# A change to a kernel

A Trainium2 kernel in raw Bass. Each change is traced through the code before it is run; then its result is given, and at the end why.

## The inputs

From the reference program:

~~~python
kernel_name = 'mk_lm_tower_d1_tok_ids768_r4_048b5e'
~~~

The reference program's inputs, by name, type and shape:

~~~text
x: int32 [32, 256]
L0_tok_scale: float32 [1]
L0_attn_W_qkv: float32 [192, 576]
L0_attn_W_proj: float32 [192, 192]
L0_attn_b_proj: float32 [192]
L0_attn_gamma: float32 [192]
L0_attn_beta: float32 [192]
L0_attn_random_features: float32 [64, 16]
L0_ffn_gamma_in: float32 [192]
L0_ffn_slots1: float32 [8, 16, 192]
L0_ffn_gamma2: float32 [8, 192]
L0_ffn_w_slot2: float32 [8, 192, 768]
L0_ffn_w1: float32 [8, 4, 192, 1024]
L0_ffn_b1: float32 [8, 4, 1024]
L0_ffn_w2: float32 [8, 4, 512, 192]
L0_ffn_b2: float32 [8, 4, 192]
~~~

## The kernel

This version passes the check below. Parts that the changes do not touch are left out, as marked.

~~~python
import concourse.bass as bass
from concourse import mybir
from contextlib import ExitStack
import numpy as np
F32 = mybir.dt.float32
F32R = mybir.dt.float32r
I32 = mybir.dt.int32
ALU = mybir.AluOpType
ACT = mybir.ActivationFunctionType
AX = mybir.AxisListType
NB, S, D = 32, 256, 192
F = D // 2
P = 128
GQ = S // 64
# ... lines 15 to 19 left out
NE, NS, E2 = 8, 16, 4
M2 = NS // E2
HID = 512
NHC = HID // P
# ... lines 24 to 26 left out
CB = 4
CT = CB * NT
# ... lines 29 to 55 left out
def passed(eng, sem, index, step=1, apart=False):
    if isinstance(index, int) and index < 0:
        return
    if apart and not isinstance(index, int):
        eng.wait_ge(sem, step)
    eng.wait_ge(sem, index * step + step)
def build(nc, x, consts, rows, tok_scale, W_qkv, W_proj, b_proj, gamma, beta, rf, gamma_in, slots1,
# ... lines 63 to 68 left out
    yn_d = nc.dram_tensor("yn_d", (NB, NE, NS, GQ, D), F32).ap()
    o2_d = nc.dram_tensor("o2_d", (NB, NE, NS, GQ, D), F32).ap()
# ... lines 71 to 98 left out
def encode(nc, ctx, sem, sb, bank, g):
# ... lines 100 to 105 left out
    tmp = sb("tmp", [NB, S])
    one = sb("one", [NB, S])
    cum = sb("cum", [NB, 3, S])
    perm = sb("perm", [NB, 3, S])
    small = sb("small", [NB, 4])
    tabs = sb("tabs", [P, 3, NB * NT])
    wraw = [sb(f"wraw{i}", [F, 3 * D]) for i in range(2)]
    ones = sb("ones", [F, F + 1])
    rfn = sb("rfn", [M, DH])
    rfr = sb("rfr", [M, HC, DH])
    sl = sb("sl", [P, D])
    sq1 = sb("sq1", [P, D])
    phn = sb("phn", [P, D])
    r1 = sb("r1", [P, 4])
    cb = sb("cb", [P, CB, S])
    kk = sb("kk", [P, 3, CT])
    kp = sb("kept", [P, CT])
    junk = sb("junk", [P, CT, S])
    cnt = sb("cnt", [P, CT])
    psc = sb("psc", [P, CT])
    ang = sb("ang", [P, CT, F])
    nr = sb("nr", [P, CT, F])
    nr2 = sb("nr2", [P, CT, F])
    rd = sb("rd", [P, CT, F])
    rd2 = sb("rd2", [P, CT, F])
    rd3 = sb("rd3", [P, CT, F])
    sn = sb("sn", [P, CT, F])
    he = sb("he", [P, CT, HX])
    hsq = sb("hsq", [P, CT, F])
    st = sb("st", [P, 8, CT])
    et = sb("et", [P, CT, F + 1])
    etT = sb("etT", [F + 1, CB, 2, P])
    s_x, s_c, s_w, s_half = sem("p0_x"), sem("p0_const"), sem("p0_weights"), sem("p0_half")
    s_cum, s_rank_d = sem("p0_ranks"), sem("p0_rank_stored")
    s_pe = sem("p0_products")
    s_ones, s_rfr = sem("p0_ones"), sem("p0_rfr")
    s_ssq, s_pw, s_phn = sem("p0_ssq"), sem("p0_pow"), sem("p0_phn")
    chain = sem("p0_dve_chain")
    s_cb, s_pos, s_ang = sem("enc_cb"), sem("enc_position"), sem("enc_angle")
    s_red, s_sin_in, s_sin = sem("enc_reduce"), sem("enc_reduced"), sem("enc_sin")
    s_he, s_hsq = sem("enc_he"), sem("enc_squares")
    s_var, s_ve, s_rs, s_mr = sem("enc_var"), sem("enc_ve"), sem("enc_rstd"), sem("enc_mr")
# ... lines 148 to 163 stand in the diff
        sp.dma_start(row[:, :, :], g["rows"]).then_inc(s_x, 16)
        sp.dma_start(small[:, 0:1], g["tok_scale"].partition_broadcast(NB)).then_inc(s_x, 16)
        sp.dma_start(cst[:, :], g["consts"]).then_inc(s_c, 16)
        for i in range(2):
            sp.dma_start(wraw[i][:, :], g["W_qkv"][i * F:(i + 1) * F, :]).then_inc(s_w, 16)
            sp.dma_start(wp[i][0:F, :], g["W_proj"][i * F:(i + 1) * F, :]).then_inc(s_w, 16)
        sp.dma_start(wp[1][F:F + 1, :], g["b_proj"].unsqueeze(0)).then_inc(s_w, 16)
        sp.dma_start(rfn[:, :], g["rf"]).then_inc(s_w, 16)
        sp.dma_start(sl[:, :], g["slots1"].rearrange("e s d -> (e s) d")).then_inc(s_w, 16)
        for dst, src in ((g["gam"], "gamma"), (g["bet"], "beta"), (g["gin"], "gamma_in")):
            sp.dma_start(dst[:, :], g[src].partition_broadcast(P)).then_inc(s_w, 16)
        for e in range(NE):
            sp.dma_start(g["g2r"][e * NS:(e + 1) * NS, :],
                         g["gamma2"][e].partition_broadcast(NS)).then_inc(s_w, 16)
        sp.wait_ge(s_cum, 1)
        sp.dma_start(g["rank_d"], cum[:, 0, :]).then_inc(s_rank_d, 16)
        sp.wait_ge(s_rank_d, 16)
        def head(i):
            passed(sp, s_pos, 3 * i - 2, apart=True)
            sp.dma_start(cb[:, :, :], g["rank_d"][bass.ts(i, CB), :].partition_broadcast(P)).then_inc(s_cb, 16)
        def tail(i):
            passed(sp, s_mr, i, apart=True)
            sp.dma_start(g["enc_d"].rearrange("(n c) p t f -> n p c t f", c=CB)[i],
                         he[:, :, :].rearrange("p (c t) f -> p c t f", t=NT)).then_inc(s_std, 16)
# ... lines 188 to 194 stand in the diff
    def _(dve):
        v = nc.vector
        links = [0]
        def link(ins):
            links[0] += 1
            ins.then_inc(chain, 1)
            dve.wait_ge(chain, links[0])
        v.memset(half[:, :], -0.5).then_inc(s_half, 1)
        v.memset(one[:, :], 1.0)
        v.memset(ones[:, :], 1.0).then_inc(s_ones, 1)
        dve.wait_ge(s_x, 48)
        link(v.tensor_copy(xf[:, :], xi[:, :]))
        link(v.tensor_scalar(tmp[:, :], xf[:, :], 0.0, None, ALU.not_equal))
        link(v.scalar_tensor_tensor(keep[:, :], xf[:, :], 1.0, tmp[:, :], ALU.not_equal, ALU.mult))
        link(v.scalar_tensor_tensor(tmp[:, :], xf[:, :], 2.0, keep[:, :], ALU.not_equal, ALU.mult))
        link(v.tensor_tensor(xf[:, :], tmp[:, :], row[:, 0, :], ALU.mult))
        link(v.reduce_max(small[:, 1:2], xf[:, :], AX.X))
        link(v.tensor_scalar(small[:, 2:3], small[:, 1:2], -1.0, 1e-6, ALU.add, ALU.add))
        link(v.reciprocal(small[:, 3:4], small[:, 2:3]))
        link(v.tensor_tensor(small[:, 1:2], small[:, 3:4], small[:, 0:1], ALU.mult))
        link(v.tensor_tensor(keep[:, :], tmp[:, :], row[:, 1, :], ALU.mult))
        link(v.tensor_tensor(xf[:, :], tmp[:, :], keep[:, :], ALU.subtract))
        v.tensor_tensor_scan(cum[:, 0, :], one[:, :], tmp[:, :], 0.0, ALU.mult, ALU.add).then_inc(s_cum, 1)
        v.tensor_tensor_scan(cum[:, 1, :], one[:, :], keep[:, :], 0.0, ALU.mult, ALU.add)
        link(v.tensor_tensor_scan(cum[:, 2, :], one[:, :], xf[:, :], 0.0, ALU.mult, ALU.add))
        for r in range(2):
            v.tensor_copy(perm[:, 0, :].rearrange("b (j r) -> b r j", r=2)[:, r, :],
                          cum[:, 1 + r, :].rearrange("b (j r) -> b r j", r=2)[:, r, :])
        v.tensor_copy(perm[:, 1, :], tmp[:, :])
        link(v.tensor_scalar(perm[:, 2, :], one[:, :], small[:, 1:2], None, ALU.mult))
        dve.wait_ge(s_pe, 1)
        v.tensor_copy(tabs[:, :, :].rearrange("p a (b t) -> p a t b", t=NT)[:, :, 0, :],
                      bank[0][:, 0:3 * NT * NB].rearrange("p (a t b) -> p a t b", a=3, t=NT)[:, :, 0, :])
        link(v.tensor_copy(tabs[:, :, :].rearrange("p a (b t) -> p a t b", t=NT)[:, :, 1, :],
                           bank[0][:, 0:3 * NT * NB].rearrange("p (a t b) -> p a t b", a=3, t=NT)[:, :, 1, :]))
        v.memset(r1[:, :], 0.0)
        dve.wait_ge(s_w, 16 * 18)
        dve.wait_ge(s_c, 16)
        for i in range(2):
            v.tensor_copy(wv[i][0:F, :], wraw[i][:, 2 * D:3 * D])
            for r in range(2):
                v.tensor_copy(wqk[i][0:F, :, r, :], wraw[i][:, 0:2 * D].rearrange("p (c n) -> p c n", c=2 * NC_))
# ... lines 237 to 254 left out
        def step(i, tail):
            passed(dve, s_pos, 3 * i - 2)
            passed(dve, s_pos, 3 * i - 1)
            v.tensor_scalar(kk[:, :, :], tabs[:, :, bass.ts(i, CT)], 1.0, None, ALU.mult).then_inc(s_pos, 1)
            passed(dve, s_pos, 3 * i)
            dve.wait_ge(s_cb, 16 * i + 16)
            for t in range(CT):
                ins = v.tensor_scalar(junk[:, t, :], cb[:, t // NT, :], kk[:, 0, t:t + 1], 0.0, ALU.is_lt, ALU.add,
                                      accum_out=cnt[:, t:t + 1])
            ins.then_inc(s_pos, 1)
            passed(dve, s_pos, 3 * i + 1)
            passed(dve, s_ang, i - 1)
            v.tensor_tensor(psc[:, :], cnt[:, :], kk[:, 2, :], ALU.mult).then_inc(s_pos, 1)
            if tail:
                stats(i - 1)
            passed(dve, s_he, i - 1)
            v.tensor_scalar(kp[:, :], kk[:, 1, :], 1.0, None, ALU.mult).then_inc(s_red, 1)
            passed(dve, s_ang, i)
            v.tensor_scalar(nr[:, :, :], ang[:, :, :], float(1.0 / TWO_PI), ROUND, ALU.mult, ALU.add).then_inc(s_red, 1)
            passed(dve, s_red, 5 * i + 1)
            v.tensor_scalar(nr2[:, :, :], nr[:, :, :], -ROUND, None, ALU.add).then_inc(s_red, 1)
            passed(dve, s_red, 5 * i + 2)
            v.scalar_tensor_tensor(rd[:, :, :], nr2[:, :, :], -PI_HI, ang[:, :, :], ALU.mult, ALU.add).then_inc(s_red, 1)
            passed(dve, s_red, 5 * i + 3)
            v.scalar_tensor_tensor(rd2[:, :, :], nr2[:, :, :], -PI_LO, rd[:, :, :], ALU.mult, ALU.add).then_inc(s_red, 1)
            passed(dve, s_red, 5 * i + 4)
            passed(dve, s_sin, i - 1)
            v.tensor_scalar(rd3[:, :, :], rd2[:, :, :], PI_MAX, -PI_MAX, ALU.min, ALU.max).then_inc(s_sin_in, 1)
# ... lines 283 to 297 left out
        step(0, False)
        step(1, True)
        with dve.Fori(2, NB // CB, 1) as i:
            step(i, True)
        stats(NB // CB - 1)
    @block.scalar
    def _(act):
# ... lines 305 to 328 left out
        def step(i):
            squares(i - 1)
            angles(i)
            sines(i)
            turned(i - 1)
# ... lines 334 to 336 left out
        step(1)
        with act.Fori(2, NB // CB, 1) as i:
            step(i)
        squares(NB // CB - 1)
        turned(NB // CB - 1)
    @block.gpsimd
    def _(pool):
# ... lines 344 to 363 left out
        def step(i):
            scaled(i - 1)
            kept(i)
        kept(0)
        step(1)
        with pool.Fori(2, NB // CB, 1) as i:
            step(i)
        scaled(NB // CB - 1)
    @block.tensor
    def _(pe):
# ... lines 374 to 401 left out
        with pe.Fori(1, NB // CB, 1) as i:
            chunk(i)
def attend(nc, ctx, sem, sb, bank, g):
# ... lines 405 to 407 left out
    two = range(2)
# ... lines 409 to 468 left out
    def pipeline(eng, iteration, last):
# ... lines 470 to 477 left out
        with eng.Fori(3, NB // 2, 1) as a:
# ... lines 479 to 483 left out
    def _(sp):
        def iteration(a, u, n, step):
            if step[0]:
                passed(sp, v_mm, n - 2, apart=True)
                passed(sp, prep2, n - 2, apart=True)
                sp.dma_start(encT[u][:, :], g["encT_d"][n]).then_inc(s_ld[u], 16)
                sp.dma_start(enc[u][:, :, :], g["enc_d"][n]).then_inc(s_ld[u], 16)
            if step[3]:
                l, v = n - 3, 1 - u
                passed(sp, e_c, l, apart=True)
                sp.dma_start(g["h2_d"][l], h2[v][:, :, :]).then_inc(s_h2[v], 16)
                passed(sp, c_ev, l, apart=True)
                sp.dma_start(g["combT_d"][l], cT[v][:, :]).then_inc(s_h2[v], 16)
                passed(sp, sl_y, l, apart=True)
# ... lines 498 to 503 left out
    def _(pe):
        mm, tr = nc.tensor.matmul, nc.tensor.transpose
        pe.wait_ge(s_init, 2)
        def iteration(a, u, n, step):
# ... lines 508 to 605 left out
            A, B, C = step
# ... lines 607 to 642 left out
    def _(dve):
# ... lines 644 to 648 left out
        def iteration(a, u, n, step):
# ... lines 650 to 677 left out
            def y_():
# ... lines 679 to 686 left out
                passed(dve, y_bs, m, apart=True)
# ... lines 688 to 705 left out
            def f2_():
# ... lines 707 to 710 left out
                passed(dve, h_bs, m, apart=True)
# ... lines 712 to 758 left out
            A, B, C, E = step
# ... lines 760 to 790 left out
    def _(act):
        f = nc.scalar.activation
        def iteration(a, u, n, step):
# ... lines 794 to 833 left out
            A, B, C = step
# ... lines 835 to 859 left out
    def _(pool):
        p = nc.gpsimd
        def iteration(a, u, n, step):
# ... lines 863 to 871 left out
                p.tensor_tensor(xs[:, :, :], hh[u][:, :, :], enc[u][:, :, F:F + 1].to_broadcast([P, NT, D]),
                                ALU.mult).then_inc(prep1, 1)
                p.tensor_tensor(hb[u][:, :, :], hh[u][:, :, :], bet[:, :].unsqueeze(1).to_broadcast([P, NT, D]), ALU.add)
                passed(pool, prep1, n)
                p.tensor_tensor(xh[u][:, :, :], xs[:, :, :], enc[u][:, :, F + 1:F + 2].to_broadcast([P, NT, D]),
                                ALU.add).then_inc(prep2, 1)
            def rs_():
                passed(pool, y_ve, m)
                passed(pool, y_h2, m - 1)
                p.tensor_tensor(rs[:, :], ve[:, :], half[:, 0:NT], ALU.pow).then_inc(y_rs, 1)
            def f2_():
                passed(pool, h_ve, m)
                passed(pool, h_xc, m - 1)
                p.tensor_tensor(f2[:, :], ve2[:, :], half[:, 0:NT], ALU.pow).then_inc(h_f, 1)
            def xn_():
                passed(pool, h_xc, m)
                passed(pool, xnT_mm, m - 2)
                passed(pool, sl_mm, m - 2)
                p.tensor_tensor(xn[w][:, :, :], xc[:, :, :], gin[:, :].unsqueeze(1).to_broadcast([P, NT, D]),
                                ALU.mult).then_inc(h_xn, 1)
            def sr_(k):
                passed(pool, sl_e, k)
                passed(pool, sl_y, k - 1)
                p.tensor_tensor(sr[:, :], sse[:, :], half[:, 0:GQ], ALU.pow).then_inc(sl_r, 1)
            A, B, _, E = step
            if E:
                sr_(n - 3)
            if A:
                prep_()
            if B:
                rs_()
                f2_()
                xn_()
        pipeline(pool, iteration, 3)
BACK = [step for e in range(E2 + 1)
        for n in range(NHC)
        for step in ([("up", NHC * e + n)] if e < E2 else []) + ([("down", 2 * (e - 1) + n)] if e and n < 2 else [])]
FRONT_AT = {
    3: [("turn_slots", 0), ("turn_slots", 1)], 4: [("turn_slots", 2), ("turn_slots", 3)],
    5: [("turn_slots", 4), ("turn_slots", 5)], 6: [("turn_slots", 6), ("turn_slots", 7), ("inner", 0)],
    8: [("turn_inner", 0), ("inner", 1)], 9: [("turn_inner", 1)],
    10: [("turn_inner", 2), ("inner", 2)], 11: [("turn_inner", 3)],
# ... lines 914 to 922 stand in the diff
SLOTS2 = [("slots2", i) for i in range(2 * (TE // 4))]
TAIL = ([("turn_disp", 2)] + SLOTS2[4:5] + [("turn_disp", 3)] + SLOTS2[5:6] + [("bias", 0)] + SLOTS2[6:8] +
        [s for q in range(TE // 4) for s in (("back", 2 * q), ("back", 2 * q + 1), ("turn_comb", q))])
BOTH = BOTH + TAIL
ALONE = FRONT + [("turn_disp", 2), ("turn_disp", 3)] + SLOTS2[4:] + [("bias", 0)] + [("turn_comb", q) for q in range(TE // 4)]
LAST = BACK + [s for s in TAIL if s[0] == "back"]
def experts(nc, ctx, sem, sb, bank, g):
    cst, ident, half = g["cst"], g["ident"], g["half"]
    two = range(2)
    NQ = TE // 4
    NR = ROWS // P
    NU = 2 * E2
    UC = HID // 2
    DB = D - P
    yk = sb("yk", [P, TE, D + DB])
    ykT = sb("ykT", [F, 2, TE * P])
    mT = sb("mT", [F, 2, ROWS])
    ws = sb("ws", [F, 2, E2 * D])
    sqj = sb("sqj2", [P, E2, D])
    s_ss = sb("s_ss", [P, E2])
    s_sv = sb("s_sv", [P, E2])
    s_sr = sb("s_sr", [P, E2])
    se = [sb(f"se{i}", [P, E2, D]) for i in two]
    seT = sb("seT", [F, 2, TE, P])
    lm = [sb(f"lm{i}", [P, 4, P]) for i in two]
    mc = sb("mc", [P, 4])
    md = sb("md", [P, 4])
    exc = sb("exc", [P, TE, P])
    exd = [sb(f"exd{i}", [P, 4, P]) for i in two]
    zc = sb("zc", [P, TE])
    rzc = sb("rzc", [P, TE])
    zi = sb("zi", [P, 4])
    rzi = sb("rzi", [P, 4])
    cmT = sb("cmT", [P, TE, P])
    dm = sb("dm", [P, TE, P])
    sAh = sb("sAh", [P, E2, ROWS], F32R)
    sAl = sb("sAl", [P, E2, ROWS], F32R)
    sB = sb("sB", [P, E2, ROWS], F32R)
    w1r = [sb(f"w1r{i}", [P, 2, 2, UC]) for i in two]
    w1h = [sb(f"w1h{i}", [P, 2, 2, UC], F32R) for i in two]
    w1l = [sb(f"w1l{i}", [P, 2, 2, UC], F32R) for i in two]
    w2r = sb("w2r", [P, NHC, D])
    w2h = sb("w2h", [P, NHC, D], F32R)
    w2l = sb("w2l", [P, NHC, D], F32R)
    b1r = sb("b1r", [P, P])
    b1T = sb("b1T", [P, E2 * 2 * NHC])
    b2b = sb("b2b", [P, E2, D])
    gl = [sb(f"gl{i}", [P, ROWS]) for i in two]
    ah = sb("ah", [P, NHC + 1, ROWS], F32R)
    al = sb("al", [P, NHC + 1, ROWS], F32R)
    os_ = [sb(f"os{i}", [P, NR, D]) for i in two]
    oS = sb("oS", [P, TE, D])
    o2 = [os_[i // 2][:, 2 * (i % 2):2 * (i % 2) + 2, :] for i in range(4)]
    s_zero = sem("b1_cleared")
    yk_dup, s_ws, s_b1, s_b2 = sem("yk_doubled"), sem("ws_loaded"), sem("b1_loaded"), sem("b2_loaded")
    s_yk = [sem(f"yk_loaded{h}") for h in two]
    s_w1 = [sem(f"w1_loaded{i}") for i in two]
    s_w2 = sem("w2_loaded")
    w1_hi, w1_lo, w2_hi, w2_lo = sem("w1_hi"), sem("w1_lo"), sem("w2_hi"), sem("w2_lo")
    b1_mm, b1_ev = sem("b1_mm"), sem("b1_ev")
    yT_mm, yT_ev, mean = sem("yT_mm"), sem("yT_ev"), sem("mean")
    se_mm, se_sq, se_v, se_r, se_n = (sem(n) for n in ("se_mm", "se_sq", "se_v", "se_r", "se_n"))
    seT_mm, seT_e0, seT_e1 = (sem(n) for n in ("seT_mm", "seT_e0", "seT_e1"))
    l_mm, l_add, c_max, c_sub, lT_mm, d_max, d_sub, l_exp = (
        sem(n) for n in ("l_mm", "l_add", "c_max", "c_sub", "lT_mm", "d_max", "d_sub", "l_exp"))
    z_c, z_d, z_r, e_n, d_mm, t_d, c_mm, t_c = (
        sem(n) for n in ("z_c", "z_d", "z_r", "e_n", "d_mm", "t_d", "c_mm", "t_c"))
    s2_mm, s2_hi, s2_lo = (sem(n) for n in ("s2_mm", "s2_hi", "s2_lo"))
    u_mm, u_gl, u_act, a_hi, a_lo, o_mm, o_ev = (sem(n) for n in ("u_mm", "u_gelu", "u_act", "a_hi", "a_lo", "oo_mm", "oo_ev"))
    s_os = [sem(f"shuffled{i}") for i in two]
    s_o2 = [sem(f"o2_stored{i}") for i in range(4)]
    x_mm, x_rz, x_ev = (sem(n) for n in ("x_mm", "x_rz", "x_ev"))
    block = ctx.enter_context(nc.Block())
    S2_BANKS = (2, 5, 6, 3)
    BACK_BANKS = (4, 7, 5, 6)
    SH = 4
    def all_experts(eng, run):
        run(ALONE, None, 0)
        run(BOTH, 0, 1)
        with eng.Fori(1, NE - 1, 1) as k:
            run(BOTH, k, k + 1)
        run(LAST, NE - 1, None)
    @block.sync
    def _(sp):
        def load_front(f):
            passed(sp, s2_mm, 2 * NQ * (f - 1) + 2 * NQ - 1, apart=True)
            src = g["yn_d"].rearrange("(t b) e s q d -> e b (s q) t d", b=2)[f]
            for h in two:
                tiles = slice(h * TE // 2, (h + 1) * TE // 2)
                for b in two:
                    sp.dma_start(yk[64 * b:64 * b + 64, tiles, 0:D], src[b][:, tiles, :]).then_inc(s_yk[h], 16)
            passed(sp, se_mm, NR * (f - 1) + NR - 1, apart=True)
            sp.dma_start(ws[:, :, :], g["w_slot2"].rearrange("e (c p) n -> e p c n", c=2)[f]).then_inc(s_ws, 16)
            if isinstance(f, int) and f == 0:
                sp.wait_ge(s_zero, 1)
            passed(sp, b1_mm, f - 1, apart=True)
            sp.dma_start(b1r[0:E2 * 2 * NHC, :], g["b1"].rearrange("k e (c p) -> k (e c) p", p=P)[f]).then_inc(s_b1, 16)
        def load_b2(k):
            passed(sp, o_ev, 2 * E2 * (k - 1) + 2 * E2 - 1, apart=True)
            sp.dma_start(b2b[:, :, :], g["b2"][k].partition_broadcast(P)).then_inc(s_b2, 16)
        def load_w1(k, j):
            passed(sp, w1_lo, NU * k + j - 2, apart=True)
            src = g["w1"].rearrange("k e d (c u n) -> k e u d c n", c=2, u=2)[k, j // 2, j % 2]
            sp.dma_start(w1r[j % 2][:, 0, :, :], src[0:P]).then_inc(s_w1[j % 2], 16)
            for r in two:
                sp.dma_start(w1r[j % 2][r * DB:(r + 1) * DB, 1, :, :], src[P:D]).then_inc(s_w1[j % 2], 16)
        def load_w2(k, e):
            passed(sp, w2_lo, E2 * k + e - 1, apart=True)
            sp.dma_start(w2r[:, :, :], g["w2"].rearrange("k e (c p) n -> k e p c n", p=P)[k, e]).then_inc(s_w2, 16)
        def run(order, k, f):
            if k is None:
                load_front(f)
                load_w1(0, 0)
                load_w1(0, 1)
                load_w2(0, 0)
                load_b2(0)
                load_w1(0, 2)
                return
            if f is not None:
                load_front(f)
            for name, i in order:
                if name == "up" and i % 2 == 1:
                    j = i // 2 + 3
                    if j < NU:
                        load_w1(k, j)
                    elif f is not None:
                        load_w1(f, j - NU)
                    if i % NHC == 3:
                        if i // NHC + 1 < E2:
                            load_w2(k, i // NHC + 1)
                        elif f is not None:
                            load_w2(f, 0)
                elif name == "down" and i % 2 == 1:
                    e = i // 2
                    passed(sp, o_ev, 2 * E2 * k + i, apart=True)
                    if e == 0:
                        passed(sp, x_mm, 8 * (k - 1) + 7, apart=True)
                    for j in range(4):
                        sp.dma_start(oS[:, :, :].rearrange("p (r j) d -> p j r d", j=4)[32 * e:32 * e + 32, j, :, :],
# ... lines 1062 to 1075 stand in the diff
        def turn_slots(f, i):
            if i == 0:
                passed(pe, s_yk[0], f, 32)
                passed(pe, x_ev, 8 * (f - 2) + 7)
                passed(pe, b1_ev, f - 1)
            if i == 4:
                passed(pe, s_yk[1], f, 32)
            if i < 2:
                passed(pe, s2_lo, 2 * NQ * (f - 1) + 2 * NQ - 1)
            passed(pe, yT_ev, 8 * f + i - 2)
            for c in two:
                for t in two:
                    ins = tr(bank[5 + i % 2][0:F, (2 * c + t) * P:(2 * c + t + 1) * P], yk[:, 2 * i + t, c * F:(c + 1) * F], ident)
            ins.then_inc(yT_mm, 1)
        def inner(f, r):
            if r == 0:
                pe.wait_ge(s_ws, 16 * f + 16)
                passed(pe, yT_ev, 8 * f + 7)
            passed(pe, mean, NR * f + r)
            passed(pe, se_n, NR * f + r - 1)
            for h in two:
                for c in two:
                    ins = mm(bank[5 + h][:, 0:2 * D], mT[:, c, r * P:(r + 1) * P], ws[:, c, h * 2 * D:(h + 1) * 2 * D],
                             start=c == 0, stop=c == 1)
            ins.then_inc(se_mm, 1)
        def turn_inner(f, i):
            r, c = i // 2, i % 2
            passed(pe, se_n, NR * f + r)
            passed(pe, seT_e0 if c else seT_e1, NR * f + r - (1 - c))
            for e in range(E2):
                ins = tr(bank[7][0:F, e * P:(e + 1) * P], se[r % 2][:, e, c * F:(c + 1) * F], ident)
            ins.then_inc(seT_mm, 1)
        def logits(f, q):
            passed(pe, seT_e0, NR * f + q)
            passed(pe, seT_e1, NR * f + q)
            passed(pe, l_add, NQ * f + q - 1)
            for j in range(4):
                t = 4 * q + j
                for c in two:
                    ins = mm(bank[5][:, j * P:(j + 1) * P], ykT[:, c, t * P:(t + 1) * P], seT[:, c, t, :],
                             start=c == 0, stop=c == 1)
            ins.then_inc(l_mm, 1)
        def turn_logits(f, q):
# ... lines 1119 to 1123 left out
        def turn_disp(f, q):
# ... lines 1125 to 1131 left out
        def slots2(f, k, i):
# ... lines 1133 to 1136 left out
            if i == 0:
                if k is not None:
# ... lines 1139 to 1141 left out
            elif i == 3:
                if k is not None:
# ... lines 1144 to 1154 left out
        def turn_comb(f, k, q):
# ... lines 1156 to 1158 left out
            elif k is not None:
# ... lines 1160 to 1163 left out
        def up(k, n):
            e, h = n // NHC, n % NHC
            j = n // 2
            cols = slice((n % 2) * P, (n % 2 + 1) * P)
            if n % 2 == 0:
                passed(pe, w1_lo, NU * k + j)
            if n == 0:
                passed(pe, s2_lo, 2 * NQ * k + 2 * NQ - 1)
                passed(pe, t_c, NQ * k + NQ - 2)
            if n == 1:
                passed(pe, t_c, NQ * k + NQ - 1)
            if n > 1:
                passed(pe, u_act, 16 * k + n - 2)
            wh, wl = w1h[j % 2], w1l[j % 2]
            for c, b in ((1, 2), (0, 0)):
                out = bank[b + n % 2][:, :]
                mm(out, wh[:, 0, c, cols], sAh[:, e, :], start=True, stop=False)
                mm(out, wh[:, 0, c, cols], sAl[:, e, :], start=False, stop=False)
                mm(out, wl[:, 0, c, cols], sAh[:, e, :], start=False, stop=False)
                mm(out, wh[:, 1, c, cols], sB[:, e, :], start=False, stop=False)
                ins = mm(out, wl[0:DB, 1, c, cols], sB[0:DB, e, :], start=False, stop=True)
            ins.then_inc(u_mm, 1)
        def down(k, n):
            e, i = n // 2, n % 2
            if i == 0:
                passed(pe, a_lo, 16 * k + NHC * e + NHC - 1)
                passed(pe, w2_lo, E2 * k + e)
            if n == 0:
                passed(pe, x_ev, 8 * (k - 1) + 7)
            else:
                passed(pe, o_ev, 2 * E2 * k + n - 1)
            for r in range(2 * i, 2 * i + 2):
                out, cols = bank[4][:, (r % 2) * D:(r % 2 + 1) * D], slice(r * P, (r + 1) * P)
                for h in range(NHC):
                    mm(out, ah[:, (NHC * e + h) % (NHC + 1), cols], w2h[:, h, :], start=h == 0, stop=False)
                    mm(out, ah[:, (NHC * e + h) % (NHC + 1), cols], w2l[:, h, :], start=False, stop=False)
                    ins = mm(out, al[:, (NHC * e + h) % (NHC + 1), cols], w2h[:, h, :], start=False, stop=h == NHC - 1)
            ins.then_inc(o_mm, 1)
        def back(k, f, i):
            if i == 0:
                for j in two:
                    passed(pe, s_os[j], 2 * k + 1, 16 * SH)
                passed(pe, o_ev, 2 * E2 * k + 2 * E2 - 1)
                passed(pe, t_c, NQ * k + NQ - 1)
            elif i >= 4:
                passed(pe, x_ev, 8 * k + i - 4)
            elif f is not None:
                if i == 1:
                    passed(pe, b1_ev, f)
                else:
                    passed(pe, s2_lo, 2 * NQ * f + i + 3)
            for t in two:
                ins = mm(bank[BACK_BANKS[i % 4]][:, t * D:(t + 1) * D], cmT[:, 2 * i + t, :], oS[:, 2 * i + t, :], start=True, stop=True)
            ins.then_inc(x_mm, 1)
        def run(order, k, f):
            for name, i in order:
# ... lines 1220 to 1225 left out
                elif name == "logits":
                    logits(f, i)
                elif name == "turn_logits":
                    turn_logits(f, i)
                elif name == "turn_disp":
                    turn_disp(f, i)
                elif name == "slots2":
                    slots2(f, k, i)
# ... lines 1234 to 1237 left out
                elif name == "up":
                    up(k, i)
                elif name == "down":
                    down(k, i)
                elif name == "back":
                    back(k, f, i)
        all_experts(pe, run)
    @block.vector
    def _(dve):
# ... lines 1247 to 1271 left out
        def logits(f, q):
# ... lines 1273 to 1284 left out
        def turn_logits(f, q):
# ... lines 1286 to 1293 left out
        def sums(f, q):
# ... lines 1295 to 1300 left out
            v.reciprocal(rzi[:, :], zi[:, :]).then_inc(z_r, 1)
            if q == 0:
                passed(dve, x_rz, f - 1)
            v.reduce_sum(zc[:, 4 * q:4 * q + 4], exc[:, 4 * q:4 * q + 4, :], AX.X).then_inc(z_c, 1)
        def slots2(f, i):
            q, c = i // 2, i % 2
            passed(dve, s2_hi, 2 * NQ * f + i)
            lo, hi = (slice(0, P), sAh) if c == 0 else (slice(DB, P), sB)
            out = sAl if c == 0 else sB
            v.tensor_tensor(out[lo, :, P * q:P * (q + 1)].rearrange("p e (j n) -> p j e n", j=4),
                            bank[S2_BANKS[i % 4]][lo, :].rearrange("p (j e n) -> p j e n", j=4, e=E2),
                            hi[lo, :, P * q:P * (q + 1)].rearrange("p e (j n) -> p j e n", j=4).bitcast(F32),
                            ALU.subtract).then_inc(s2_lo, 1)
        def bias(f):
            passed(dve, b1_mm, f)
            v.tensor_copy(b1T[:, :], bank[7][:, 0:E2 * 2 * NHC]).then_inc(b1_ev, 1)
        def low(k, n):
            passed(dve, a_hi, 16 * k + n)
            v.tensor_tensor(al[:, n % (NHC + 1), :], gl[n % 2][:, :], ah[:, n % (NHC + 1), :].bitcast(F32), ALU.subtract).then_inc(a_lo, 1)
        def up(k, n):
            passed(dve, u_gl, 16 * k + n)
            c = n // NHC * 2 * NHC + n % NHC
            v.scalar_tensor_tensor(gl[n % 2][:, :], bank[n % 2][:, :], b1T[:, c:c + 1], gl[n % 2][:, :],
                                   ALU.add, ALU.mult).then_inc(u_act, 1)
        def down(k, n):
            e, i = n // 2, n % 2
            passed(dve, o_mm, 2 * E2 * k + n)
            if n == 0:
                dve.wait_ge(s_b2, 16 * k + 16)
            if i == 0:
                passed(dve, s_os[e % 2], 2 * k + e // 2 - 1, 16 * SH)
                if e < 2:
                    for j in two:
                        passed(dve, s_o2[2 * e + j], 2 * k - 1, 32)
            v.tensor_tensor(os_[e % 2][:, 2 * i:2 * i + 2, :], bank[4][:, 0:2 * D].rearrange("p (r d) -> p r d", r=2),
                            b2b[:, e, :].unsqueeze(1).to_broadcast([P, 2, D]), ALU.add).then_inc(o_ev, 1)
        def back(k, i):
            passed(dve, x_mm, 8 * k + i)
            if i == 0:
                passed(dve, x_rz, k)
            if i >= 4:
                passed(dve, s_o2[i % 4], 2 * k, 32)
# ... lines 1343 to 1349 stand in the diff
                elif name == "inner":
                    inner(f, i)
                elif name == "turn_inner":
                    turn_inner(f, i)
                elif name == "logits":
                    logits(f, i)
                elif name == "turn_logits":
                    turn_logits(f, i)
                elif name == "sums":
                    sums(f, i)
                elif name == "slots2":
                    slots2(f, i)
# ... lines 1362 to 1376 stand in the diff
                v.reciprocal(rzc[:, :], zc[:, :]).then_inc(x_rz, 1)
        all_experts(dve, run)
    @block.scalar
    def _(act):
        f_ = nc.scalar.activation
        def split_w1(k, j):
            passed(act, s_w1[j % 2], 4 * k + j // 2, 48)
            passed(act, u_mm, 16 * k + 2 * (j - 2) + 1)
            f_(w1h[j % 2][:, :, :, :], w1r[j % 2][:, :, :, :], ACT.Copy).then_inc(w1_hi, 1)
        def split_w2(k, e):
            passed(act, s_w2, E2 * k + e, 16)
            passed(act, o_mm, 2 * (E2 * k + e - 1) + 1)
            f_(w2h[:, :, :], w2r[:, :, :], ACT.Copy).then_inc(w2_hi, 1)
        def turn_slots(f, i):
            passed(act, yT_mm, 8 * f + i)
            f_(ykT[:, :, 256 * i:256 * (i + 1)], bank[5 + i % 2][0:F, :].rearrange("p (c n) -> p c n", c=2),
               ACT.Copy).then_inc(yT_ev, 1)
            if i == 7:
                for h in two:
                    passed(act, s_yk[h], f, 32)
                f_(yk[:, :, D:D + DB], yk[:, :, P:D], ACT.Copy).then_inc(yk_dup, 1)
        def inner(f, r):
            passed(act, se_mm, NR * f + r)
            passed(act, se_v, NR * f + r - 1)
            for e in range(E2):
                ins = f_(sqj[:, e, :], bank[5 + e // 2][:, (e % 2) * D:(e % 2 + 1) * D], ACT.Square, accum_out=s_ss[:, e:e + 1])
            ins.then_inc(se_sq, 1)
        def turn_inner(f, i):
            if i % 2 == 0:
                r = i // 2
                passed(act, seT_mm, 2 * (NR * f + r))
                f_(seT[:, 0, 4 * r:4 * r + 4, :].rearrange("p t (e n) -> p t e n", e=E2),
                   bank[7][0:F, :].rearrange("p (e t n) -> p t e n", e=E2, t=4), ACT.Copy).then_inc(seT_e0, 1)
        def exp(f, q):
            i = NQ * f + q
            passed(act, c_sub, i)
            f_(exc[:, 4 * q:4 * q + 4, :], exc[:, 4 * q:4 * q + 4, :], ACT.Exp)
            passed(act, d_sub, i)
            f_(exd[q % 2][:, :, :], exd[q % 2][:, :, :], ACT.Exp).then_inc(l_exp, 1)
        def turn_disp(f, q):
            passed(act, d_mm, NQ * f + q)
            f_(dm[:, 4 * q:4 * q + 4, :].rearrange("p t n -> p (t n)"), bank[7][:, :], ACT.Copy).then_inc(t_d, 1)
        def slots2(f, i):
            q, c = i // 2, i % 2
            passed(act, s2_mm, 2 * NQ * f + i)
            f_((sB if c else sAh)[:, :, P * q:P * (q + 1)].rearrange("p e (j n) -> p j e n", j=4),
               bank[S2_BANKS[i % 4]][:, :].rearrange("p (j e n) -> p j e n", j=4, e=E2), ACT.Copy).then_inc(s2_hi, 1)
        def turn_comb(f, q):
# ... lines 1425 to 1430 stand in the diff
                passed(act, o_mm, 2 * E2 * (k - 1) + 2 * E2 - 1)
            else:
                passed(act, o_mm, 2 * (E2 * k + (n - NHC - 1) // NHC) + 1)
            f_(ah[:, n % (NHC + 1), :], gl[n % 2][:, :], ACT.Copy).then_inc(a_hi, 1)
        def up(k, n):
            i = 16 * k + n
            passed(act, u_mm, i)
            if n == 0:
                passed(act, b1_ev, k)
            passed(act, a_lo, i - 2)
            c = n // NHC * 2 * NHC + NHC + n % NHC
            f_(gl[n % 2][:, :], bank[2 + n % 2][:, :], ACT.Gelu_apprx_tanh, bias=b1T[:, c:c + 1]).then_inc(u_gl, 1)
        def run(order, k, f):
            if k is None:
                split_w1(0, 0)
            for name, i in order:
                if name == "turn_slots":
                    turn_slots(f, i)
                elif name == "inner":
                    inner(f, i)
                elif name == "turn_inner":
                    turn_inner(f, i)
                elif name == "exp":
                    exp(f, i)
                elif name == "turn_disp":
# ... lines 1456 to 1477 stand in the diff
        def split_w1(k, j):
            passed(pool, w1_hi, NU * k + j)
            p.tensor_tensor(w1l[j % 2][:, :, :, :].rearrange("p a c n -> p (a c n)"),
                            w1r[j % 2][:, :, :, :].rearrange("p a c n -> p (a c n)"),
                            w1h[j % 2][:, :, :, :].rearrange("p a c n -> p (a c n)").bitcast(F32), ALU.subtract).then_inc(w1_lo, 1)
        def run(order, k, f):
            if k is None:
                split_w1(0, 0)
            for name, n in order:
                if name == "inner":
                    i = NR * f + n
                    passed(pool, se_v, i)
                    passed(pool, se_n, i - 1)
                    p.tensor_tensor(s_sr[:, :], s_sv[:, :], half[:, 0:E2], ALU.pow).then_inc(se_r, 1)
                elif name == "sums":
                    passed(pool, z_r, NQ * f + n)
                    p.tensor_tensor(exd[n % 2][:, :, :], exd[n % 2][:, :, :], rzi[:, :].unsqueeze(2).to_broadcast([P, 4, P]),
                                    ALU.mult).then_inc(e_n, 1)
                elif name == "up":
                    if n % 2 == 0:
                        if n // 2 + 1 < NU:
# ... lines 1499 to 1505 stand in the diff
def combine(nc, ctx, sem, sb, bank, g):
    two = range(2)
    o2 = [sb(f"o2b{i}", [P, GQ, D]) for i in two]
    cT = [sb(f"cTb{i}", [P, S]) for i in two]
    h2 = [sb(f"h2b{i}", [P, NT, D + 1]) for i in two]
    rz = sb("rzb", [P, 2, NT])
    ob = [sb(f"ob{i}", [P, NT, D]) for i in two]
    s_ld = [sem(f"c_loaded{i}") for i in two]
    s_st = [sem(f"c_stored{i}") for i in two]
    c_mm, c_rz, c_ev = sem("tokens_mm"), sem("tokens_rz"), sem("tokens_out")
    block = ctx.enter_context(nc.Block())
    LD = 3
    def each_pair(eng, body):
        for u in two:
            body(0, u)
        with eng.Fori(1, NB // 2, 1) as a:
            for u in two:
                body(a, u)
    @block.sync
    def _(sp):
        def body(a, u):
            n = 2 * a + u
            passed(sp, c_ev, n - 2, apart=True)
            sp.dma_start(o2[u][:, :, :], g["o2_d"][n].rearrange("e s q d -> (e s) q d")).then_inc(s_ld[u], 16)
            sp.dma_start(cT[u][:, :], g["combT_d"][n]).then_inc(s_ld[u], 16)
            sp.dma_start(h2[u][:, :, :], g["h2_d"][n]).then_inc(s_ld[u], 16)
        each_pair(sp, body)
    @block.tensor
    def _(pe):
        def body(a, u):
            n = 2 * a + u
            passed(pe, s_ld[u], a, 16 * LD)
            passed(pe, c_ev, n - 2)
            for t in two:
                for q in two:
                    c = t * P + 64 * q
                    ins = nc.tensor.matmul(bank[u][64 * q:64 * q + 64, t * D:(t + 1) * D], cT[u][:, c:c + 64],
                                           o2[u][:, 2 * t + q, :], start=True, stop=True)
            ins.then_inc(c_mm, 1)
        each_pair(pe, body)
    @block.vector
# ... lines 1547 to 1586 left out
~~~

## The check

Each version is built for the chip and then run in the instruction-level simulator with its race detector on. The run must end, and the outputs must be finite and agree with the reference within bounds. A version can fail by a data race, a semaphore race, a deadlock, NaN or inf, wrong values, a read of memory that it has not written, or a refusal by the build. The simulator fills memory that was never written with NaN and refuses most reads of bytes that still belong to an earlier tile. The race detector takes semaphore waits and drains, with what follows from them, as order. Queue order serves between TensorE's matmuls and transposes, except in the row-tile case below; on another engine it does not order a compute instruction's write after an earlier compute instruction's read, whatever the distance. It also counts as data races, when nothing orders them, two engines on one PSUM bank and 32-partition quadrant, reads included; two matmuls from different row tiles of one tiling mode into one bank and quadrant; and two Pool instructions in which different Q7 cores both read or both write the same 16 partitions, the cores being counted from each operand's start partition. A wait on an engine's compute instruction covers its earlier compute instructions. Most reads of SBUF or PSUM bytes last written under another tensor's name are refused, padding included.

## Change 1, to the kernel above

~~~diff
--- before.py
+++ after.py
@@ -148,16 +148,6 @@
     s_et, s_etT_mm, s_etT = sem("enc_et"), sem("enc_etT_mm"), sem("enc_etT")
     s_std, s_stdT = sem("enc_stored"), sem("encT_stored")
     block = ctx.enter_context(nc.Block())
-    def chunks(eng, head, tail):
-        n = NB // CB
-        def step(i):
-            head(i)
-            tail(i - 1)
-        head(0)
-        step(1)
-        with eng.Fori(2, n, 1) as i:
-            step(i)
-        tail(n - 1)
     @block.sync
     def _(sp):
         sp.dma_start(xi[:, :], g["x"]).then_inc(s_x, 16)
@@ -188,7 +178,14 @@
             passed(sp, s_etT, i, apart=True)
             sp.dma_start(g["encT_d"].rearrange("(n c) p s -> n p c s", c=CB)[i],
                          etT[:, :, :, :].rearrange("p c r s -> p c (r s)")).then_inc(s_stdT, 16)
-        chunks(sp, head, tail)
+        n = NB // CB
+        head(0)
+        head(1)
+        with sp.Fori(2, n, 1) as i:
+            head(i)
+            tail(i - 2)
+        tail(n - 2)
+        tail(n - 1)
         sp.wait_ge(s_std, 16 * (NB // CB))
         sp.wait_ge(s_stdT, 16 * (NB // CB))
     @block.vector
@@ -914,9 +911,9 @@
     12: [("turn_inner", 4), ("inner", 3)], 13: [("turn_inner", 5)],
     14: [("turn_inner", 6), ("logits", 0)], 15: [("turn_inner", 7), ("turn_logits", 0), ("logits", 1)],
     16: [("turn_logits", 1)], 17: [("exp", 0), ("exp", 1)], 18: [("logits", 2), ("sums", 0), ("sums", 1)],
-    19: [("turn_disp", 0), ("turn_logits", 2), ("logits", 3)], 20: [("turn_disp", 1), ("turn_logits", 3)],
-    21: [("slots2", 0), ("slots2", 1)], 22: [("exp", 2), ("exp", 3), ("slots2", 2)],
-    23: [("sums", 2), ("sums", 3), ("slots2", 3)],
+    19: [("turn_logits", 2), ("logits", 3), ("turn_disp", 0)], 20: [("turn_disp", 1), ("turn_logits", 3)],
+    21: [("exp", 2), ("exp", 3), ("slots2", 0), ("slots2", 1)], 22: [("sums", 2), ("sums", 3), ("slots2", 2)],
+    23: [("slots2", 3)],
 }
 FRONT = [step for n in sorted(FRONT_AT) for step in FRONT_AT[n]]
 BOTH = [step for n in range(len(BACK)) for step in [BACK[n]] + FRONT_AT.get(n, [])]
@@ -1062,14 +1059,7 @@
                                      os_[e % 2][32 * j:32 * j + 32, :, :]).then_inc(s_os[e % 2], 16)
                     if e == E2 - 1 and f is not None:
                         load_b2(f)
-                elif name == "back":
-                    passed(sp, x_ev, 8 * k + i, apart=True)
-                    dst = g["o2_d"].rearrange("(t b) e s q d -> e b (s q) t d", b=2)[k]
-                    for b in two:
-                        sp.dma_start(dst[b][:, 2 * i:2 * i + 2, :], o2[i % 4][64 * b:64 * b + 64, :, :]).then_inc(s_o2[i % 4], 16)
         all_experts(sp, run)
-        for i in range(4):
-            sp.wait_ge(s_o2[i], 32 * 2 * NE)
     @block.tensor
     def _(pe):
         mm, tr = nc.tensor.matmul, nc.tensor.transpose
@@ -1343,7 +1333,11 @@
             v.tensor_tensor(o2[i % 4], bank[BACK_BANKS[i % 4]][:, 0:2 * D].rearrange("p (t d) -> p t d", t=2),
                             rzc[:, 2 * i:2 * i + 2].unsqueeze(2).to_broadcast([P, 2, D]), ALU.mult).then_inc(x_ev, 1)
         def run(order, k, f):
+            late = None
             for name, i in order:
+                if late is not None and name in ("up", "down"):
+                    low(k, late)
+                    late = None
                 if name == "turn_slots":
                     if i % 2:
                         means(f, i // 2)
@@ -1362,15 +1356,16 @@
                 elif name == "bias":
                     bias(f)
                 elif name == "up":
-                    if i > 0:
-                        low(k, i - 1)
                     up(k, i)
-                    if i == 15:
-                        low(k, i)
                 elif name == "down":
                     down(k, i)
                 elif name == "back":
                     back(k, i)
+                if name == "up":
+                    late = i
+                elif late is not None:
+                    low(k, late)
+                    late = None
             if f is not None:
                 passed(dve, z_c, NQ * f + NQ - 1)
                 passed(dve, x_ev, 8 * (f - 1) + 7)
@@ -1425,6 +1420,11 @@
             passed(act, c_mm, NQ * f + q)
             passed(act, x_mm, 8 * (f - 1) + 2 * q + 1)
             f_(cmT[:, 4 * q:4 * q + 4, :].rearrange("p t n -> p (t n)"), bank[q % 2][:, :], ACT.Copy).then_inc(t_c, 1)
+        def back(k, i):
+            passed(act, x_ev, 8 * k + i)
+            dst = g["o2_d"].rearrange("(t b) e s q d -> e b (s q) t d", b=2)[k]
+            for b in two:
+                act.dma_start(dst[b][:, 2 * i:2 * i + 2, :], o2[i % 4][64 * b:64 * b + 64, :, :]).then_inc(s_o2[i % 4], 16)
         def high(k, n):
             passed(act, u_act, 16 * k + n)
             if n < NHC + 1:
@@ -1456,22 +1456,23 @@
                     turn_disp(f, i)
                 elif name == "slots2":
                     slots2(f, i)
+                elif name == "back":
+                    back(k, i)
                 elif name == "turn_comb":
                     turn_comb(f, i)
                 elif name == "up":
+                    up(k, i)
                     if i % 2 == 0:
                         if i // 2 + 1 < NU:
                             split_w1(k, i // 2 + 1)
                         elif f is not None:
                             split_w1(f, 0)
-                    if i > 0:
-                        high(k, i - 1)
-                    up(k, i)
-                    if i % NHC == 2:
+                    if i == 1 or (i % NHC == 2 and i > 2):
                         split_w2(k, i // NHC)
-                    if i == 15:
-                        high(k, i)
+                    high(k, i)
         all_experts(act, run)
+        for i in range(4):
+            act.wait_ge(s_o2[i], 32 * 2 * NE)
     @block.gpsimd
     def _(pool):
         p = nc.gpsimd
@@ -1499,7 +1500,7 @@
                             split_w1(k, n // 2 + 1)
                         elif f is not None:
                             split_w1(f, 0)
-                    if n % NHC == 2:
+                    if n == 1 or (n % NHC == 2 and n > 2):
                         passed(pool, w2_hi, E2 * k + n // NHC)
                         p.tensor_tensor(w2l[:, :, :], w2r[:, :, :], w2h[:, :, :].bitcast(F32), ALU.subtract).then_inc(w2_lo, 1)
         all_experts(pool, run)
~~~

### Trace

1. The hunks in order.
   - encode: `chunks` is removed. The sync queue now runs head(0), head(1), then head(i) and tail(i-2), then two tails. It touches cb, he, etT, s_cb, s_std and s_stdT.
   - FRONT_AT: at 19 `turn_disp 0` moves behind `logits 3`. At 21 to 23 the exps and sums 2, 3 move ahead of some slots2 steps. It touches exd, exc and banks 2, 5, 6, 7.
   - experts, sync: the `back` stores and the final s_o2 waits are removed.
   - experts, vector: `low(k, i)` moves from just before up(i+1) to after up(i), at most one list item later. It touches al, gl, ah, a_lo.
   - experts, scalar: a new `back` issues the o2_d stores.
   - experts, scalar run: up(i) comes first, then the splits, then `high(k, i)` in the same item. split_w2 for e=0 moves from i=2 to i=1. The final s_o2 waits are added. It touches w1h, w2h, ah, gl.
   - experts, gpsimd: the w2 split for e=0 moves from n=2 to n=1.

2. encode. Can the late tail starve head? `passed(sp, s_pos, 3 * i - 2, apart=True)` asks s_pos >= 3i-1, the second increment of DVE step i-1. For i=2 that is 5, step 1's counting. Step 1's counting needs step 0 finished, and step 0's printed waits touch no store. For i=3 the value is 8, in step 2. Step 2 needs step 1, whose `passed(dve, s_he, i - 1)` concerns chunk 0. Tail(0) is issued right after head(2), ahead of head(3). At i=7, tail(5) follows head(7), and tails 6 and 7 close. All 8 chunks are stored, which matches `16 * (NB // CB)`. The writers of he and etT are in lines left out; no cycle shows in the printed lines.

3. FRONT_AT at 19. Does PE logits(3), now ahead of turn_disp(0), wait on something behind it? Its waits are seT_e0, seT_e1 and `passed(pe, l_add, NQ * f + q - 1)`. The last is DVE logits(2), from item 18. The waits of turn_logits and turn_disp on PE are left out. At 21, ACT exp(2) and exp(3) need c_sub and d_sub from DVE items 18 to 20, and sums(2) at 22 follows exp(2) at 21. Nothing printed fails here.

4. The o2 stores on ACT. Each waits `passed(act, x_ev, 8 * k + i)`, the DVE write of `o2[i % 4]`. For i >= 4, DVE waits `s_o2[i % 4], 2 * k, 32`, that is 64k+32, which the store of i-4 supplies. ACT issues that store earlier in its list. The total per semaphore is 8 x 64 = 512, equal to `32 * 2 * NE`. The Trainium skill's DMA page says that a DMA issued from ACT is HWDGE like one from SP, so the issuer is legal. The sync queue's remaining oS write keeps its own wait, `passed(sp, x_mm, 8 * (k - 1) + 7, apart=True)`. The new stores lack `apart`. Its purpose is not printed, but the exact wait is still emitted.

5. The split of w2. ACT at i=1 runs split_w2(k, 0), then at 6, 10 and 14 e = 1, 2, 3. Pool uses the same condition, so w2_hi and w2_lo counts agree. For k=0 the wait is o_mm index -1, skipped. For k=1 it is index 7, value 8, down 7 of k=0, already behind on PE. split_w1 at i=2 has j=2 and waits u_mm index 1, value 2, which PE up(1) gives. This closes.

6. DVE low. After up(3) at item 3, turn_slots 0 is handled, then low(3). After up(15) at item 21 the next name is exp, then low(15). gl[n % 2] is refilled by ACT up(n+2) only after a_lo index n. The data order holds.

7. ACT high moved ahead of front items. BACK is laid out by hand. e=0 gives up 0 to 3 at items 0 to 3. e=1 gives up 4 (item 4), down 0 (5), up 5 (6), down 1 (7), up 6 (8), up 7 (9). FRONT_AT[6] is `("turn_slots", 6), ("turn_slots", 7), ("inner", 0)`, placed between up 5 and down 1.

8. high(k, 5) takes the else branch: `passed(act, o_mm, 2 * (E2 * k + (n - NHC - 1) // NHC) + 1)`. With k=0, n=5 and NHC=4 the quotient is 0, the index is 1 and the wait is o_mm >= 2. o_mm rises once per PE down, so down(0, 1) is needed. This guards slot 5 % 5 = 0 of ah. Before the change, high(5) stood at item 8, after down 1. Now it stands at item 6, ahead of it. Does PE reach down 1 while ACT stands in high(5)?

9. PE list at item 6 with k=0, f=1.
   - up(5) waits u_act index 3, available.
   - turn_slots(1, 6) waits yT_ev index 12 and turn_slots(1, 7) index 13. Those are ACT turn_slots 4 and 5 of items 4 and 5, already done.
   - inner(1, 0) runs `passed(pe, yT_ev, 8 * f + 7)`, that is yT_ev >= 16. The ALONE pass gave 8, and turn_slots 0 to 7 of f=1 give 9 to 16. The sixteenth is ACT turn_slots(1, 7).
   - down(0, 1) comes only after inner in PE's list.

10. ACT list at item 6: up(5), no split since 5 is odd and 5 % 4 is 1, high(5), then turn_slots 6, turn_slots 7, inner 0. So ACT turn_slots(1, 7) stands behind high(5).

11. The cycle: ACT high(0, 5) waits for PE down(0, 1). PE down(0, 1) sits behind PE inner(1, 0). PE inner(1, 0) waits for yT_ev = 16 from ACT turn_slots(1, 7). That sits behind ACT high(0, 5). Could another increment break it? Only PE down raises o_mm, and in the printed lines only ACT turn_slots raises yT_ev. Each sequencer takes its waits in program order, so neither moves. DVE stops too, at low(5), which needs a_hi.

12. Is the stop reached? Before item 6, high(0) to high(4) take the n < 5 branch with index -1, skipped for k=0. down 0 needs a_lo index 3, from low(3) on DVE after turn_slots 0 of item 3. high(3) sits right after up(3) on ACT and needs only u_act, so it passes. The kernel therefore advances to item 6 of the first `run(BOTH, 0, 1)`.

13. Forecast: the encode reorder, the stores on ACT and the w2 shift close in the printed lines. The cycle of step 11 holds on every schedule, because it rests on list order and exact counts. No certain fault is met before it. The kernel should hang in the experts block in its first overlapped pass.

Verdict before the run: it deadlocks (chance of passing: 3 in 100).

### Result

The version deadlocked.

~~~text
DeadlockException: Deadlock detected!
simulate(): machine quiescent with 11 timeline(s) still parked — deadlock:
  Core 0: ACT waits for PE, PE waits for ACT.
  The program has branches, so an instruction said to be still to come may never run.
  Core 0: ACT is stuck at I-6778 (Activation, kernel.py:1434): oo_mm (Sem236) is 1 and must be >= 2. PE I-3908 (Matmult, kernel.py:1190) would add 1, but comes 28 instructions after I-3879, where PE is stuck; 22 more instructions would add to it.
  Core 0: PE is stuck at I-3879 (EventSemaphore, just before kernel.py:1088): yT_ev (Sem202) is 14 and must be >= 16. ACT I-6780 (Activation, kernel.py:1387) would add 1, but comes 1 instruction after I-6778, where ACT is stuck; 9 more instructions would add to it.
  Core 0: DVE is stuck at I-5871 (TensorTensor, kernel.py:1309): a_hi (Sem234) is 5 and must be >= 6. ACT I-6778 (Activation, kernel.py:1434) would add 1, but ACT is stuck at it; 42 more instructions would add to it.
  Core 0: SP is stuck at I-3113 (DMACopy, kernel.py:1058): oo_ev (Sem237) is 
~~~

## Trying a fix

Step 11 found it: oo_mm is 1 of 2 at ACT `high(0, 5)`, yT_ev 14 of 16 at PE `inner`, a_hi 5 of 6 at DVE `low(0, 5)`. `high` 9 and 13 repeat the slip; each of these highs and lows belongs at its odd `down`. The SP line is cut.

~~~diff
--- before.py
+++ after.py
@@ -1364,5 +1364,5 @@
                 if name == "up":
                     late = i
-                elif late is not None:
+                elif late is not None and (late == 1 or late % NHC != 1):
                     low(k, late)
                     late = None
@@ -1470,5 +1470,8 @@
                     if i == 1 or (i % NHC == 2 and i > 2):
                         split_w2(k, i // NHC)
-                    high(k, i)
+                    if i == 1 or i % NHC != 1:
+                        high(k, i)
+                elif name == "down" and i % 2 == 1 and i < 2 * E2 - 1:
+                    high(k, 2 * i + 3)
         all_experts(act, run)
         for i in range(4):
~~~

`down` 1, 3 and 5 now carry `high` 5, 9 and 13, so ACT serves the front steps first; DVE holds the matching `low` until that `down`. The order 0 to 15 and both totals stay. PE `down` 1 needs only DVE `down` 0, so no new cycle appears. The first hang hid the overlapped form of the reordered slots2 and sums steps and the ACT stores, whose partners are partly left out; a race there is the main risk. Chance of passing: 82 in 100.

The patched version passed the check.

The run confirms that holding `high` 5, 9 and 13 until their odd `down` together with their `low` calls, lets every pass finish; nothing was run on a chip. Only `high` 5 is shown to hang: `high` 9 and 13 also stood ahead of their odd `down`, but no printed wait of PE at items 12 and 18 needs a step behind them, and they were not tried apart. The patch cures the fault, and keeps the rest of the change. It gives up part of the earlier placement for three `high` and three `low` calls. Whether the DVE hold is needed was not tested: the ACT hunk never ran alone, and the DVE bodies of `means` and `inner` are left out.

## Why change 1 failed

Each engine takes its waits in program order, so a wait must not stand ahead of a step that the engine supplying it needs first. The rule comes from the code and the message. Before the change, `high(k, i - 1)` ran in the next up, behind the odd down. A chip would be harmed: the Trainium skill's page on debugging hangs lists unsatisfiable semaphore waits as a cause of hangs.

The trace in hindsight. The forecast was right. Step 11 decided it, on the wait of step 8 and the list order of steps 9 and 10. Step 9 has one false detail: "ACT turn_slots 4 and 5 of items 4 and 5". `FRONT_AT` puts both at item 5; item 4 holds turn_slots 2 and 3. The stopping value of yT_ev is unaffected. Steps 2 and 3 rested partly on left-out lines, and said so for the writers of he and etT and for the PE waits of turn_logits and turn_disp. The patched version keeps the encode order, the new `FRONT_AT` order, the ACT stores and the w2 split, and its pass settles those doubts for the check.

To carry over. When a wait-bearing step is moved earlier in one engine's in-order list, find the list item that satisfies its wait, and check that the other engine needs nothing that now stands behind the moved step before reaching it.
